# A change to a kernel

A Trainium2 kernel in raw Bass. Each change is traced through the code before it is run; then its result is given, and at the end why.

## The inputs

From the reference program:

~~~python
kernel_name = 'mk_audio_tower_d2_tok_audfeat512_r4_ba1c73'
~~~

The reference program's inputs, by name, type and shape:

~~~text
x: float32 [32, 750, 64]
L0_tok_W: float32 [1024, 128]
L0_tok_b: float32 [128]
L0_tok_gamma: float32 [128]
L0_tok_beta: float32 [128]
L0_attn_A_log: float32 [128, 16]
L0_attn_ln_gamma: float32 [128]
L0_attn_ln_beta: float32 [128]
L0_attn_delta_W: float32 [128, 1]
L0_attn_delta_b: float32 [1]
L0_attn_B_W: float32 [128, 2048]
L0_attn_B_b: float32 [2048]
L0_attn_C_W: float32 [128, 2048]
L0_attn_C_b: float32 [2048]
L0_attn_D_W: float32 [128, 128]
L0_attn_D_b: float32 [128]
L0_attn_D_scale: float32 [128]
L0_attn_key_W: float32 [128, 64]
L0_attn_key_b: float32 [64]
L0_attn_recall_W: float32 [64, 128]
L0_attn_recall_b: float32 [128]
L0_attn_gate_W: float32 [128, 1]
L0_attn_gate_b: float32 [1]
L0_attn_M: float32 [64, 64]
L0_ffn_w_gating: float32 [128, 6]
L0_ffn_gamma: float32 [128]
L0_ffn_w1: float32 [6, 128, 512]
L0_ffn_w2: float32 [6, 512, 128]
L1_attn_qkv_w: float32 [384, 128]
L1_attn_qkv_b: float32 [384]
L1_attn_rpb: float32 [16, 13]
L1_attn_proj_w: float32 [128, 128]
L1_attn_proj_b: float32 [128]
L1_ffn_router_w: float32 [11, 128]
L1_ffn_W1: float32 [6, 128, 341]
L1_ffn_b1: float32 [6, 341]
L1_ffn_W2: float32 [6, 341, 128]
L1_ffn_b2: float32 [6, 128]
~~~

## The kernel

This version passes the check below. Parts that the changes do not touch are left out, as marked.

~~~python
import math
from contextlib import ExitStack
import concourse.bass as bass
from concourse import mybir
def audio_tower(nc, t, out):
    f32 = mybir.dt.float32
    f32r = mybir.dt.float32r
    ALU = mybir.AluOpType
    ACT = mybir.ActivationFunctionType
    AX = mybir.AxisListType.X
    B, L, D = out.shape
    CB = 4
    NCH = B // CB
    NP = NCH // 2
    CT = CB * L
    TOK = B * L
    G = L + 1
    NS = 16
    NE = 6
# ... lines 20 to 27 stand in the diff
    NPART = 11
    LG0 = 400
# ... lines 30 to 33 left out
    SCALE = float(D // HEADS) ** -0.5
# ... lines 35 to 37 left out
    names = [("tok_b", 1), ("ln_gamma", 1), ("ln_beta", 1), ("D_b", 1), ("D_scale", 1),
             ("recall_b", 1), ("ffn_gamma", 1), ("qkv_b", 3), ("A_log", NS), ("B_b", NS),
             ("C_b", NS), ("b1", 2 * NE), ("delta_b", 1), ("gate_b", 1)]
# ... lines 41 to 45 left out
    with ctx:
        def sb(name, shape, dt=f32):
            return ctx.enter_context(nc.sbuf_tensor("s_" + name, shape, dt))
        def sem(name):
            return ctx.enter_context(nc.semaphore(name))
        xfm = sb("xfm", [128, TOK])
        xnfm = sb("xnfm", [128, TOK])
        H = sb("H", [L, B, D])
        cols = sb("cols", [128, NCOL])
        rows = sb("rows", [128, 4, D])
        ident = sb("ident", [128, 128])
        wprep = sb("wprep", [128, 6, 128])
# ... lines 58 to 84 left out
        psum = ctx.enter_context(nc.psum_tensor("psum", [128, 8, 512], f32))
# ... lines 86 to 94 left out
        def take(*shape, parts=128):
            n = 1
            for s in shape:
                n *= s
            view = R[0:parts, taken[0]:taken[0] + n]
            taken[0] += n
            assert taken[0] <= R_COLS
            if len(shape) > 1:
                ax = "abcd"[:len(shape)]
                view = view.rearrange("p (" + " ".join(ax) + ") -> p " + " ".join(ax),
                                      **{x: s for x, s in zip(ax, shape)})
            return view
        def bank(b, parts=128, n=CT):
            return psum[0:parts, b, 0:n]
# ... lines 109 to 119 left out
        def wait_apart(eng, s, value):
            eng.wait_ge(s, value)
            if not isinstance(value, int):
                eng.sem_inc(apart, 1)
        class Tally:
            def __init__(self, eng, s):
                self.eng, self.sem, self.base, self.n = eng, s, 0, 0
            def add(self, ins):
                self.n += 1
                return ins.then_inc(self.sem, 1)
            def wait(self, apart=False):
                (wait_apart(self.eng, self.sem, self.base + self.n) if apart
                 else self.eng.wait_ge(self.sem, self.base + self.n))
# ... lines 133 to 139 left out
        def stage_end(eng, k):
            eng.drain().then_inc(stage_done, 1)
            eng.wait_ge(stage_done, 4 * (k - 2))
        def fm(tile, c):
            return tile[:, bass.ds(c * CT, CT)]
        def seqs(tile, c):
            return tile[:, bass.ds(c * CB, CB), :]
        def col(name, k=0):
            return cols[:, at[name] + k:at[name] + k + 1]
# ... lines 149 to 157 left out
        def norm_stats(dve, nm, step, src, u, two=False):
# ... lines 159 to 191 left out
        def norm_second(act, nm, u, c, keep=None):
# ... lines 193 to 195 left out
            for j in range(CB):
                dst = xs1[:, u, j, :]
                if keep is not None:
                    dst = keep[:, bass.ds(c * CB + j, 1), :].rearrange("p a d -> p (a d)")
# ... lines 200 to 212 left out
        def norm_copies(act, nm, u, c, banks, scale=None, bias=None, dst=xfm, hi=None):
            for w in range(nm.n):
# ... lines 215 to 220 left out
                else:
                    act.activation(fm(hi, c), bank(b), ACT.Identity, scale=scale, bias=bias)
                    ins = act.activation(fm(xnfm, c), bank(b), ACT.Identity, scale=scale, bias=bias)
# ... lines 224 to 227 left out
        y_fm = take(2, CT)
# ... lines 229 to 250 left out
        ea = take(TOK)
        ra = take(2, TOK)
# ... lines 253 to 262 stand in the diff
        part = sb("part", [128, 2, NH])
        mean = sb("mean", [128, 2])
        skip_b = sb("skip_b", [128, 1])
# ... lines 266 to 275 left out
        last_read, y_summed = sem("last_read"), sem("y_summed")
        fresh()
        Y = xnfm
        sig = take(2, CT)
        cF = take(2, CT)
        lgx = take(2, CT)
# ... lines 282 to 293 left out
        r1 = take(B, parts=L)
        r2 = take(B, parts=L)
        r3 = take(B, parts=L)
# ... lines 297 to 304 left out
        before = take(L, parts=L)
# ... lines 306 to 323 left out
        tile_e = sb("tile_e", [1, NTILE], mybir.dt.int32)
# ... lines 325 to 346 left out
        fresh()
        hid = take(2, HT, TS)
# ... lines 349 to 355 stand in the diff
        w_proj = take(D)
        sel = take(K, 2 * HEADS)
# ... lines 358 to 367 stand in the diff
        ones4 = take(D, parts=CB)
        assert d_end <= W_AT and taken[0] == W_AT + W_COLS
        fresh()
        qkv = take(2, 3, CT)
        prod = take(K, CT)
        S_fm = take(CT, parts=OH)
        P_tm = take(2, CB, OH, parts=L)
        P_hi, P_lo = (x[0:OH, 2 * CT:4 * CT].rearrange("p (u t) -> p u t", u=2) for x in (xn_hi, xn_lo))
        spread_r = xn_hi[0:OH, 4 * CT:4 * CT + K * D].rearrange("p (o d) -> p o d", o=K)
        spread_ready, P_hi_ready = sem("spread_ready"), sem("P_hi_ready")
        pv = take(2, CT)
        pv_t = take(2, CT)
        mx = take(2, CB, HEADS, parts=L)
        sm = take(2, CB, HEADS, parts=L)
# ... lines 382 to 384 left out
        qkv_mm, qkv_ready = sem("qkv_mm"), sem("qkv_ready")
        prod_r, S_mm, S_ready = sem("at_prod"), sem("S_mm"), sem("S_ready")
        ST_ready, sub_done, exp_done, P_ready = sem("ST_ready"), sem("sub_done"), sem("exp_done"), sem("P_ready")
        PT_ready, P_fm_ready = sem("PT_ready"), sem("P_fm_ready")
# ... lines 389 to 394 stand in the diff
        srep = take(CB)
        z = take(8, 16, parts=CB)
# ... lines 397 to 401 left out
        ewp = take(NE, NPART, parts=CB)
        ewr = take(NE, parts=CB)
        ewd = take(NE, CB, parts=CB)
        ew = take(NE, CB)
# ... lines 406 to 411 left out
        srep_ready, lgt_mm, rt_max, rt_exp = sem("srep_ready"), sem("lgt_mm"), sem("rt_max"), sem("rt_exp")
        wc_ready, wcT_mm, wcT_ready = sem("wc_ready"), sem("wcT_mm"), sem("wcT_ready")
# ... lines 414 to 428 stand in the diff
        @block.sync
        def _(sp):
# ... lines 431 to 442 left out
            sp.dma_start(smallw[:, 0:NE + NPART], t["smallw"]).then_inc(wload, 16)
# ... lines 444 to 460 left out
            sp.wait_ge(last_read, NH)
            for dst, name in ((token, "token"), (before, "before"), (first_n, "first_n"),
                              (rest, "rest"), (sign, "sign"), (thr, "thr"), (tile_no, "tile_no"),
                              (tile_at, "tile_at"), (tile_rest, "tile_rest")):
                sp.dma_start(dst, t[name]).then_inc(rt_const, 16)
            sp.wait_ge(skip_mm, NH)
            sp.dma_start(w2, t["w2"]).then_inc(w2_ready, 16)
# ... lines 468 to 474 stand in the diff
            x_at = [sp.alloc_register("x_at0"), sp.alloc_register("x_at1")]
# ... lines 476 to 498 left out
            for c in range(NCH):
                if c >= 2:
                    sp.wait_ge(og_ready[c % 2], 16 * (c // 2))
                sp.dma_start(seqs(OG, c), y_rows[c * CT:(c + 1) * CT].rearrange("(b l) d -> l b d", l=L))\
# ... lines 503 to 519 left out
        def _(pool):
# ... lines 521 to 591 left out
            for n in range(NTILE):
                pool.wait_ge(id_ready, 2 + n + 1)
                pool.wait_ge(ot_ready, n + 3)
                pool.indirect_dma_start(y_rows, bass.IndirectOffsetOnAxis(ap=ids[:, n:n + 1], axis=0),
# ... lines 596 to 599 left out
            def add_expert(f, e):
                if not 0 <= f < NCH:
# ... lines 602 to 611 stand in the diff
                u = 1 - c % 2
                pool.wait_ge(nE.var_ready, c + 1)
# ... lines 614 to 622 left out
            def projection_bias(c):
                pool.wait_ge(nE.xs_ready, c + 1)
                h = seqs(H, c)
                pool.tensor_tensor(h, h, rows[0:L, 2:3, :].to_broadcast([L, CB, D]), ALU.add).then_inc(bias_added, 1)
# ... lines 627 to 636 left out
                        after_second()
            step.add(pool.memset(euler, math.e))
# ... lines 639 to 645 stand in the diff
                    rstd_e(c + 1)
                add_expert(c - 2, 0)
                add_expert(c - 2, 1)
                if 1 <= c <= NCH:
                    rstd_f(c - 1)
# ... lines 651 to 656 stand in the diff
                    second_share(c - 1)
            stage_end(pool, 5)
        @block.scalar
        def _(act):
# ... lines 661 to 665 left out
            act.sem_inc(y_fm_ready, 2)
            act.sem_inc(nA.xT_free, 2)
            def load_table(func, k):
                act.activation(unused[:, k:k + 1], ident[:, 0:1], func)
            def bias_copy(c):
# ... lines 671 to 673 left out
                act.activation(y_fm[:, u], bank(u), ACT.Identity, bias=col("tok_b"), scale=1.0)\
                    .then_inc(y_fm_ready, 1)
            def embed_norm(c):
# ... lines 677 to 680 left out
                for j in range(CB):
                    ins = act.activation(yn[:, u, j, :], bank_tm(2 + u)[:, j, :], ACT.Identity,
                                         scale=rstd0[:, u, j:j + 1], bias=nmr0[:, u, j:j + 1])
                ins.then_inc(yT_free, 1)
            def softplus(c):
                d = dl[:, 1 + c * CT:1 + c * CT + CT]
# ... lines 687 to 689 left out
                act.activation(d, d, ACT.Ln, bias=1.0, scale=1.0).then_inc(delta_act, 1)
            def weights_hi(i, s):
                act.wait_ge(wBC_ready, 16 * i + 16)
                act.activation(w_hi[:, s], wBC[:, :, :, :], ACT.Copy).then_inc(w_hi_ready, 1)
# ... lines 694 to 701 left out
            act.sem_inc(nA.xs1_ready, 2)
# ... lines 703 to 723 left out
            act.sem_inc(bc_free, NH)
# ... lines 725 to 752 left out
            def silus(i, us=(0, 1), first=False):
                for u in us:
                    n = i * 2 + u
                    act.wait_ge(prod_ready, n + 1)
                    for h in range(NH):
                        wait_apart(act, bc_mm, n * 2 * NH + h + 1)
                        act.activation(group(bufB, u, h), psum[:, h * HB:(h + 1) * HB, 0:CT], ACT.Silu,
                                       bias=cols[:, bass.ds(n + at["B_b"], 1)], scale=1.0,
# ... lines 761 to 763 left out
                    for h in range(NH):
                        wait_apart(act, bc_mm, n * 2 * NH + NH + h + 1)
                        act.activation(group(bufC, u, h), psum[:, h * HB:(h + 1) * HB, 0:CT], ACT.Silu,
                                       bias=cols[:, bass.ds(n + at["C_b"], 1)], scale=1.0).then_inc(bc_free, 1)
# ... lines 768 to 791 left out
            act.sem_inc(nC.xT_free, 2)
# ... lines 793 to 802 left out
            act.sem_inc(nC.xs1_ready, 2)
# ... lines 804 to 817 left out
            act.sem_inc(hid_ready, 2)
            act.sem_inc(ot_ready, 2)
# ... lines 820 to 824 left out
            def rows_out(t, u, stored=None):
# ... lines 826 to 828 left out
                act.activation(ot[:, u], psum[:, 6 + u, 0:D], ACT.Copy).then_inc(ot_ready, 1)
# ... lines 830 to 842 left out
            act.sem_inc(nE.xT_free, 2)
            act.mul(qb, col("qkv_b"), SCALE).then_inc(qb_ready, 1)
            act.wait_ge(qb_ready, 1)
            def normed_e(c):
# ... lines 847 to 849 left out
                for j in range(CB):
                    ins = act.activation(xs[:, u, j, :], H[:, c * CB + j, :], ACT.Identity,
                                         scale=rstd[:, u, j:j + 1], bias=nmr[:, u, j:j + 1])
# ... lines 853 to 855 left out
            act.sem_inc(nF.xT_free, 2)
            act.sem_inc(f_free, 2)
            def gelus(f, lo, hi):
                if not 0 <= f < NCH:
# ... lines 860 to 872 stand in the diff
                    act.activation(qkv[:, c % 2, k], bank(b), ACT.Identity,
                                   bias=qb if k == 0 else col("qkv_b", k),
                                   scale=SCALE if k == 0 else 1.0).then_inc(qkv_ready, 1)
            def scores_out(c):
                act.wait_ge(S_mm, 4 * (c + 1))
                act.activation(S_fm, bank(3, OH), ACT.Copy).then_inc(S_ready, 1)
            def exponential(c):
# ... lines 880 to 884 left out
                load_table(ACT.Gelu, 1)
            def shares_out(c):
                act.wait_ge(PT_ready, c + 1)
                act.activation(P_hi[:, c % 2], bank(3, OH), ACT.Copy).then_inc(P_hi_ready, 1)
            for c in range(NCH + 2):
                if c < NCH:
                    qkv_out(c)
                if c == 0:
# ... lines 893 to 911 stand in the diff
            step = Tally(dve, dve_step)
            dve.wait_ge(wload, N_PREP)
            dve.wait_ge(cols_ready, 16)
            step.add(dve.tensor_tensor(w_D[:, :], wprep[:, 0, :], rows[:, 3, :], ALU.mult))
            step.add(dve.tensor_tensor(skip_b[:, 0:1], col("D_b"), col("D_scale"), ALU.mult))
# ... lines 917 to 928 left out
            def row(k):
                return rows[0:L, k:k + 1, :].to_broadcast([L, CB, D])
# ... lines 931 to 977 left out
            def memory_bias():
                dve.wait_ge(prep_mm, 2)
                step.add(dve.tensor_copy(w_mem[:, :], psum[:, 7, 0:D]))
                dve.tensor_tensor(mem_b[:, :], psum[:, 7, D:D + 1], col("recall_b"), ALU.add).then_inc(prep_read, 1)
# ... lines 982 to 1010 left out
            dve.sem_inc(th_free, 2)
            dve.sem_inc(ea_free, 1)
            dve.sem_inc(ra_free, 2)
            dve.sem_inc(prod_ready, 2)
# ... lines 1015 to 1037 left out
            def last_read_out():
# ... lines 1039 to 1041 left out
                for h in range(NH):
                    a, b = h * HB * CT, (h + 1) * HB * CT
                    dve.scalar_tensor_tensor(bufC[:, 1, a:b], bufB[:, 1, a:b], A_c[:, n:n + 1], bufC[:, 1, a:b],
                                             ALU.mult, ALU.mult).then_inc(last_read, 1)
# ... lines 1046 to 1082 left out
            dve.wait_ge(last_read, NH)
            dve.sem_inc(hm_free, 2)
            dve.sem_inc(cT_free, 2)
            dve.sem_inc(lg_free, 2)
            def memory_read(c):
# ... lines 1088 to 1094 left out
                dve.sem_inc(hm_free, 1)
                dve.tensor_tensor(cF[:, u], cF[:, u], fm(Y, c), ALU.add).then_inc(cF_ready, 1)
            def stream_sum(c):
# ... lines 1098 to 1102 left out
                dve.sem_inc(cT_free, 1)
# ... lines 1104 to 1119 left out
            def choose(i):
# ... lines 1121 to 1127 left out
                dve.sem_inc(lg_free, 2)
# ... lines 1129 to 1138 left out
            def place(i):
# ... lines 1140 to 1148 left out
                dve.tensor_copy(slot[0:L, bass.ds(i * BP, BP)], r2[:, 0:BP]).then_inc(slot_ready, 1)
# ... lines 1150 to 1154 left out
            dve.sem_inc(ones_ready, 1)
# ... lines 1156 to 1191 left out
            dve.tensor_tensor(lg, lg, by_seq(r1, B), ALU.subtract).then_inc(rt_a, 1)
# ... lines 1193 to 1199 left out
            step.add(dve.reciprocal(r4, r2))
            step.wait()
            tt(r1, r1, r4, ALU.mult)
            tt(r3, r3, r4, ALU.mult)
            tt(r3, r3, r1, ALU.add)
            step.add(dve.tensor_scalar(r3, r3, 1e-9, None, ALU.add))
            step.wait()
            step.add(dve.reciprocal(r3, r3))
            step.wait()
            tt(gate[:, :], r1, r3, ALU.mult)
            stage_end(dve, 3)
            dve.sem_inc(id_ready, 2)
            def tile_in(t, u):
# ... lines 1213 to 1215 left out
                dve.tensor_scalar(xeT[:, u], psum[:, u, 0:TS], col("ffn_gamma"), None, ALU.mult).then_inc(xeT_ready, 1)
# ... lines 1217 to 1227 left out
                step.wait()
                norm_stats(dve, nE, step, seqs(H, c), 1 - c % 2)
# ... lines 1230 to 1237 stand in the diff
            def per_head(x):
                return x.rearrange("p j (h o) -> p j h o", o=1).to_broadcast([L, CB, HEADS, K])
            def windowed(u, o, other, k, op_out):
# ... lines 1241 to 1244 left out
                for lo, at_k in ((0, o), (E1, L - K + o)):
                    yield (o3[:, :, lo:lo + E0], q3[:, :, lo:lo + E0],
                           k3[:, :, at_k:at_k + 1].to_broadcast([128, CB, E0]))
            N = slice(0, NPART)
# ... lines 1249 to 1256 left out
            def red(o, a, op):
                step.add(dve.tensor_reduce(o, a, AX, op))
# ... lines 1259 to 1262 left out
                red(s1[7], zz[7], ALU.max)
                ts(one, zz[7], s1[7], None, ALU.is_equal)
# ... lines 1265 to 1276 stand in the diff
                dve.wait_ge(fT_ready, g + 1)
                dve.wait_ge(out_done[g % 2], 16 * (g // 2 + 1))
# ... lines 1279 to 1286 left out
            def score_products(c):
                dve.wait_ge(qkv_ready, c * 3 + 2)
                q3, k3 = (qkv[:, c % 2, k].rearrange("p (j l) -> p j l", j=CB) for k in (0, 1))
                p4 = prod.rearrange("p o (j l) -> p o j l", j=CB)
                for lo, w0 in ((0, 0), (E1, L - K)):
                    dve.tensor_tensor(
                        p4[:, :, :, lo:lo + E0],
                        q3[:, :, lo:lo + E0].rearrange("p (o j) l -> p o j l", o=1).to_broadcast([D, K, CB, E0]),
                        k3[:, :, w0:w0 + K].rearrange("p j (o l) -> p o j l", l=1).to_broadcast([D, K, CB, E0]),
# ... lines 1296 to 1329 left out
            def shares_rest(c):
                dve.wait_ge(P_hi_ready, c + 1)
                dve.tensor_tensor(P_lo[:, c % 2], bank(3, OH), P_hi[:, c % 2].bitcast(f32), ALU.subtract)\
                    .then_inc(P_fm_ready, 1)
            def router_largest(f):
                dve.wait_ge(lgt_mm, f + 1)
                sums = psum[0:CB, 5, 448:448 + NPART]
# ... lines 1337 to 1339 left out
            def router_rest(f):
                step.add(dve.scalar_tensor_tensor(zz[3], zz[2], -3e38, zz[0], ALU.mult, ALU.add))
                step.wait()
                dve.tensor_reduce(s1[3], zz[3], AX, ALU.max).then_inc(rt_max, 1)
# ... lines 1344 to 1346 left out
            def router_weights(f):
# ... lines 1348 to 1353 left out
                tt(ewp, pwT, zz[5].rearrange("p (o k) -> p o k", o=1).to_broadcast([CB, NE, NPART]), ALU.mult)
# ... lines 1355 to 1358 left out
                dve.tensor_tensor(ewd, diag, ewr.rearrange("p (e o) -> p e o", o=1).to_broadcast([CB, NE, CB]),
                                  ALU.mult).then_inc(wc_ready, 1)
            def expert_weights(f):
# ... lines 1362 to 1370 stand in the diff
                dve.wait_ge(pb_mm, c * K + o + 1)
                if o >= 3:
                    dve.wait_ge(pv_add, c * (K - 1) + o - 2)
                dst_t = pv[:, c % 2] if o == 0 else pv_t[:, o % 2]
                for dst, a, b in windowed(c % 2, o, bank(6 + o % 2), 2, dst_t):
                    ins = dve.tensor_tensor(dst, a, b, ALU.mult)
                ins.then_inc(pb_free, 1)
            first_experts(0)
            for c in range(NCH + 2):
                f, att = c - 1, c < NCH
# ... lines 1381 to 1386 stand in the diff
                    first_experts(c + 1)
                if att:
                    score_products(c)
                if c == 0:
                    dve.wait_ge(v1_hi_ready, 1)
                    dve.tensor_tensor(v1_lo[:, :, :], v1, v1_hi[:, :, :].bitcast(f32), ALU.subtract).then_inc(v1_split, 1)
# ... lines 1393 to 1395 left out
                weigh_expert(f - 1, 2)
                if att:
                    scores_less_max(c)
                weigh_expert(f - 1, 3)
                if att:
                    shares(c)
                if tail:
# ... lines 1403 to 1408 stand in the diff
                    if att:
                        offset(c, o)
# ... lines 1411 to 1423 stand in the diff
                        router_weights(f)
            store_last()
            stage_end(dve, 5)
        @block.tensor
        def _(pe):
            pe.sem_inc(y_mm, 2)
            pe.sem_inc(yT_ready, 2)
            pe.sem_inc(nA.xT_ready, 4)
            pe.sem_inc(yT_free, 2)
            def embed(c, lo, hi):
# ... lines 1434 to 1439 left out
                for n in range(lo, hi):
# ... lines 1441 to 1443 left out
                    ins = pe.matmul(bank(u).rearrange("p (b l) -> p b l", b=CB), w_emb[:, j, h, :],
# ... lines 1445 to 1454 left out
            def delta(c):
                pe.wait_ge(nA.xT_free, 2 + 2 * c + 2)
                pe.wait_ge(delta_read, c + 1)
                pe.matmul(bank(6 + c % 2), wprep[:, 1, :], fm(xnfm, c), start=True, stop=True).then_inc(delta_mm, 1)
# ... lines 1459 to 1461 left out
            pe.sem_inc(delta_read, 2)
# ... lines 1463 to 1521 left out
            for h in range(NH):
                pe.wait_ge(last_read, h + 1)
# ... lines 1524 to 1526 left out
            pe.sem_inc(cT_ready, 2)
            pe.sem_inc(nC.xT_ready, 2)
            def read_memory(c):
# ... lines 1530 to 1537 left out
                pe.matmul(bank(2 + u), wprep[:, 2, :], fm(Y, c), start=True, stop=True).then_inc(hm_mm, 1)
# ... lines 1539 to 1554 left out
            pe.sem_inc(lg_mm, 2)
# ... lines 1556 to 1623 left out
            for s in (xT_mm, h_mm, o_mm):
                pe.sem_inc(s, 2)
# ... lines 1626 to 1646 left out
            def keep_busy(n):
                for _ in range(n):
                    pe.matmul(bank(2), w_proj, w_qkv.rearrange("p k d -> p (k d)")[:, 0:CT], start=True, stop=True)
# ... lines 1650 to 1653 left out
            pe.wait_ge(og_ready[0], 16)
            keep_busy(6)
# ... lines 1656 to 1688 stand in the diff
                    ins = pe.transpose(bank_tm(7)[:, j, :], facc[:, j * L:(j + 1) * L], ident[:, :])
# ... lines 1690 to 1700 stand in the diff
            def qkv_of(c):
                pe.wait_ge(nE.xT_free, c + 3)
                if c:
                    pe.wait_ge(pb_free, c * K)
                for k, b in enumerate((6, 7, 3)):
                    pe.matmul(bank(b), w_qkv[:, k, :], fm(xfm, c), start=True, stop=True).then_inc(qkv_mm, 1)
            def project(c):
                if c + 1 < NCH:
                    pe.wait_ge(qkv_ready, (c + 1) * 3 + 1)
# ... lines 1710 to 1715 left out
            def quarter(q):
                return psum[32 * q:min(32 * q + 32, OH), 3, 0:CT]
            def scores(c):
                pe.wait_ge(qkv_ready, c * 3 + 3)
                for q in range(4):
                    m = min(32, OH - 32 * q)
                    pe.matmul(quarter(q), rpb_w[:, 32 * q:32 * q + m], posc, start=True, stop=False)
                for o in range(K):
                    m = min(32, OH - 32 * (o % 4))
# ... lines 1725 to 1733 left out
            def shares_fm(c):
                pe.wait_ge(P_ready, c + 1)
                for j in range(CB):
                    ins = pe.transpose(psum[0:OH, 3, j * L:(j + 1) * L], P_tm[:, c % 2, j], ident[0:L, 0:L])
                ins.then_inc(PT_ready, 1)
            def spread_out(c, o):
# ... lines 1740 to 1745 left out
                elif o == 1:
# ... lines 1747 to 1750 left out
                pe.matmul(bank(6 + o % 2), spread_r[:, o, :], P_lo[:, c % 2], start=True, stop=False)
                pe.matmul(bank(6 + o % 2), spread_r[:, o, :], P_hi[:, c % 2], start=False, stop=True).then_inc(pb_mm, 1)
            def router_logits(f):
                pe.wait_ge(srep_ready, f + 1)
                pe.matmul(psum[0:CB, 5, 448:448 + NPART], srep, smallw[:, NE:NE + NPART], start=True, stop=True)\
# ... lines 1756 to 1760 left out
            for c in range(NCH + 2):
                f, att = c - 1, c < NCH
# ... lines 1763 to 1785 stand in the diff
                    pe.wait_ge(wF_ready, 8 * 16)
                    pe.wait_ge(v1_split, 1)
                for o in range(K):
# ... lines 1789 to 1795 stand in the diff
                        router_logits(f)
# ... lines 1797 to 1806 stand in the diff
    import numpy as np
    import concourse.bacc as bacc
    from concourse.bass_utils import run_bass_kernel_spmd
    a = {k: np.asarray(v) for k, v in inp.items()}
    B, S, C = a["x"].shape
    L = (S - 16) // 8 + 1
    G, D, CB, NS, NE, K, HEADS = L + 1, 128, 4, 16, 6, 7, 16
    f = np.float32
    def c_(x):
        return np.ascontiguousarray(x)
    t = {}
    x = a["x"][:, :G * 8].reshape(B // CB, CB, G, 512).transpose(0, 3, 1, 2)
    t["xg"] = c_(x.reshape(B // CB, 4, 128, CB * G).transpose(0, 2, 1, 3))
    w = a["L0_tok_W"].reshape(C, 2, 8, D).transpose(2, 0, 1, 3).reshape(4, 128, 2, D)
    t["w_emb"] = c_(w.transpose(1, 0, 2, 3))
    one = lambda k: a[k].reshape(D, 1)
    b1 = a["L1_ffn_b1"]
    t["cols"] = c_(np.concatenate([
        one("L0_tok_b"), one("L0_attn_ln_gamma"), one("L0_attn_ln_beta"), one("L0_attn_D_b"),
        one("L0_attn_D_scale"), one("L0_attn_recall_b"), one("L0_ffn_gamma"),
        a["L1_attn_qkv_b"].reshape(3, D).T, a["L0_attn_A_log"], a["L0_attn_B_b"].reshape(D, NS),
        a["L0_attn_C_b"].reshape(D, NS), b1[:, :2 * D].reshape(NE * 2, D).T,
        np.broadcast_to(a["L0_attn_delta_b"].reshape(1, 1), (D, 1)),
        np.broadcast_to(a["L0_attn_gate_b"].reshape(1, 1), (D, 1))], axis=1))
    t["rows"] = c_(np.broadcast_to(np.stack([a["L0_tok_gamma"], a["L0_tok_beta"], a["L1_attn_proj_b"],
                                             a["L0_attn_D_scale"]])[None], (128, 4, D)))
    t["ident"] = np.eye(128, dtype=f)
    t["w_full"] = c_(np.stack([a["L0_attn_D_W"], np.broadcast_to(a["L0_attn_delta_W"], (D, D)),
                               np.broadcast_to(a["L0_attn_gate_W"], (D, D))], axis=1))
# ... lines 1836 to 1861 left out
    t["sign"] = c_(np.broadcast_to(s.astype(f)[None], (L, NE)))
    t["thr"] = (first_n[:, None] + 128 * np.arange(NTHR)[None]).astype(f)[None]
    t["tile_no"] = np.arange(NTILE).astype(f)[None]
    t["tile_at"] = (np.where(s > 0, low, low + RX - 128)[None] - empty[:, None]
                    + 128 * s[None] * np.arange(NTILE)[:, None]).astype(f)[None]
# ... lines 1867 to 1870 left out
    bw = a["L0_attn_B_W"].reshape(D, D, NS).transpose(2, 0, 1)
    cw = a["L0_attn_C_W"].reshape(D, D, NS).transpose(2, 0, 1)
    t["wBC"] = c_(np.stack([bw, cw], axis=2).reshape(NS // 2, 2, D, 2, D).transpose(0, 2, 1, 3, 4))
    t["w1"] = c_(a["L0_ffn_w1"].transpose(1, 0, 2))
    t["w2"] = c_(a["L0_ffn_w2"].reshape(NE, 4, D, D).transpose(2, 0, 1, 3))
    t["w_qkv"] = c_(a["L1_attn_qkv_w"].reshape(3, D, D).transpose(2, 0, 1))
    t["w_proj"] = c_(a["L1_attn_proj_w"].T)
    head = np.arange(D) // (D // HEADS)
    sel = np.zeros((D, K, 2 * HEADS), f)
    spread = np.zeros((K * HEADS, K, D), f)
    rpb_w = np.zeros((K, K * HEADS), f)
    for o in range(K):
        at_o = 2 * HEADS * (o % 4) + HEADS * (o // 4)
        sel[np.arange(D), o, HEADS * (o // 4) + head] = 1
        spread[at_o + head, o, np.arange(D)] = 1
        for c in range(K):
            rpb_w[c, at_o:at_o + HEADS] = a["L1_attn_rpb"][:, c + o]
    t["sel"], t["spread"], t["rpb_w"] = sel, spread, rpb_w
    pos = np.arange(L)
# ... lines 1890 to 1899 stand in the diff
    pw = np.zeros((11, NE), f)
    for i, p in enumerate(parts):
        for j, q in enumerate(p):
            pw[i, j] = q / 6
    t["pwT"] = c_(np.broadcast_to(pw.T[None], (CB, NE, 11)))
    t["diag"] = c_(np.broadcast_to(np.eye(CB, dtype=f)[:, None, :], (CB, NE, CB)))
# ... lines 1906 to 1908 left out
    aps = {k: nc.dram_tensor("in_" + k, v.shape, f32, kind="ExternalInput").ap() for k, v in t.items()}
# ... lines 1910 to 1913 left out
~~~

## The check

Each version is built for the chip and then run in the instruction-level simulator with its race detector on. The run must end, and the outputs must be finite and agree with the reference within bounds. A version can fail by a data race, a semaphore race, a deadlock, NaN or inf, wrong values, a read of memory that it has not written, or a refusal by the build. The simulator fills memory that was never written with NaN and refuses most reads of bytes that still belong to an earlier tile.

## Change 1, to the kernel above

~~~diff
--- before.py
+++ after.py
@@ -20,8 +20,10 @@
     HID = 512
     HT = HID // D
     FF = 341
-    FT = 3
-    FR = FF - 2 * D
+    FT = 2
+    NR = -(-NE * (FF - FT * D) // D)
+    NU = NE + 1
+    NT1 = NE * FT + NR
     K = 7
     HEADS = 16
     OH = K * HEADS
@@ -253,10 +255,10 @@
         dl = take(1 + TOK)
         wBC = sb("wBC", [128, 2, 2, D])
         NPAIR = NS // 2
-        split_hi = sb("split_hi", [128, NE * FF], f32r)
-        split_lo = sb("split_lo", [128, NE * FF], f32r)
+        split_hi = sb("split_hi", [128, NT1 * D], f32r)
+        split_lo = sb("split_lo", [128, NT1 * D], f32r)
         w_hi, w_lo = (x[:, 0:8 * D].rearrange("p (s u k d) -> p s u k d", s=2, u=2, k=2) for x in (split_hi, split_lo))
-        v1_hi, v1_lo = (x[:, :].rearrange("p (e f) -> p e f", e=NE) for x in (split_hi, split_lo))
+        v1_hi, v1_lo = (x[:, :].rearrange("p (n f) -> p n f", n=NT1) for x in (split_hi, split_lo))
         xn_hi = sb("xn_hi", [128, TOK], f32r)
         xn_lo = sb("xn_lo", [128, TOK], f32r)
         w_hi_ready, w_split, x_split = sem("w_hi_ready"), sem("w_split"), sem("x_split")
@@ -349,7 +351,7 @@
         assert taken[0] <= 6 * CT
         taken[0] = R_COLS - B * D
         OG = take(B, D, parts=L)
-        W_COLS = 3 * D + D + K * 2 * HEADS + K * D + OH + CT + NE * FF + 3 * NE * D + NE + NE + NE * NPART + NE * CB + D
+        W_COLS = 3 * D + D + K * 2 * HEADS + K * D + OH + CT + 2 * NT1 * D + NR + NR * NE + NE + NE * NPART + NE * CB + D
         W_AT = R_COLS - B * D - W_COLS
         taken[0] = W_AT
         w_qkv = take(3, D)
@@ -358,10 +360,10 @@
         spread = take(K, D, parts=OH)
         rpb_w = take(OH, parts=K)
         posc = take(CT, parts=K)
-        v1 = take(NE, FF)
-        v2 = take(NE, 2, D)
-        v2b = take(NE, D, parts=FR)
-        b1b = take(NE, parts=FR)
+        v1 = take(NT1, D)
+        v2 = take(NT1, D)
+        b1r = take(NR)
+        rmask = take(NR, NE)
         b2T = take(NE)
         pwT = take(NE, NPART, parts=CB)
         diag = take(NE, CB, parts=CB)
@@ -389,6 +391,9 @@
         pb_mm, pb_free = sem("pb_mm"), sem("pb_free")
         proj_mm = sem("proj_mm")
         fh = take(3, FT, CT)
+        fr = take(NR, CT)
+        wr = take(NR, CB)
+        wrt = take(NR, CB, NE)
         facc = take(CT)
         ftmp = take(2, CT)
         fo = take(2, CB, D, parts=L)
@@ -414,15 +419,25 @@
         ew_mm, ewT_ready, bb_mm, ew_ready = sem("ew_mm"), sem("ewT_ready"), sem("bb_mm"), sem("ew_ready")
         pv_add = sem("pv_add")
         facc_add = sem("facc_add")
+        fr_weighed, fr_out = sem("fr_weighed"), sem("fr_out")
         f_mm, f_free = sem("f_mm"), sem("f_free")
         fo_mm, fo_free = sem("fo_mm"), sem("fo_free")
         fT_ready, out_ready = sem("fT_ready"), sem("out_ready")
         out_done = [sem("out_done0"), sem("out_done1")]
         FFN = ([(1, e, j) for e in (0, 1, 2) for j in range(FT)]
                + [(2, e, j) for e in (0, 1) for j in range(FT)]
-               + [(1, e, j) for e in (3, 4) for j in range(FT)] + [(2, e, j) for e in (2, 3) for j in range(FT)]
-               + [(1, 5, 0), (1, 5, 1)] + [(2, 4, j) for j in range(FT)] + [(1, 5, 2)]
-               + [(2, 5, j) for j in range(FT)])
+               + [(1, 3, 0), (1, 3, 1)] + [(1, NE, r) for r in range(NR)]
+               + [(1, 4, 0), (1, 4, 1)] + [(2, e, j) for e in (2, 3) for j in range(FT)]
+               + [(1, 5, 0), (1, 5, 1)] + [(2, e, j) for e in (4, 5) for j in range(FT)]
+               + [(2, NE, r) for r in range(NR)])
+        ORDER1 = [(e, j) for layer, e, j in FFN if layer == 1]
+        def tile_no1(f, e, j):
+            return f * NT1 + ORDER1.index((e, j))
+        def unit_out(eng, f, e):
+            if e == NE:
+                eng.wait_ge(fr_out, f + 1)
+            else:
+                eng.wait_ge(fo_free, f * NE + e + 1)
         NF = len(FFN)
         LAST = (7, 6, 5, 3)
         block = ctx.enter_context(nc.Block())
@@ -468,7 +483,7 @@
             for dst, name in ((w_qkv, "w_qkv"), (w_proj, "w_proj"), (sel, "sel"), (spread, "spread"),
                               (rpb_w, "rpb_w"), (posc, "posc")):
                 sp.dma_start(dst, t[name]).then_inc(wE_ready, 16)
-            for dst, name in ((v1, "v1"), (v2, "v2"), (v2b, "v2b"), (b1b, "b1b"), (b2T, "b2T"), (pwT, "pwT"),
+            for dst, name in ((v1, "v1"), (v2, "v2"), (b1r, "b1r"), (rmask, "rmask"), (b2T, "b2T"), (pwT, "pwT"),
                               (diag, "diag"), (ones4, "ones4")):
                 sp.dma_start(dst, t[name]).then_inc(wF_ready, 16)
             sp.wait_ge(tile_ready, 2)
@@ -602,10 +617,10 @@
                     return
                 if e == 0 and f:
                     pool.wait_ge(fT_ready, f)
-                pool.wait_ge(fo_free, f * NE + e + 3)
+                unit_out(pool, f, e)
                 if e:
-                    pool.wait_ge(facc_add, f * NE + e + 2)
-                a3, t3 = (x.rearrange("p (j l) -> p j l", j=CB) for x in (facc, ftmp[:, e % 2]))
+                    pool.wait_ge(facc_add, f * NU + e)
+                a3, t3 = (x.rearrange("p (j l) -> p j l", j=CB) for x in (facc, ftmp[:, (f * NU + e) % 2]))
                 other = bb.rearrange("p (j o) -> p j o", o=1).to_broadcast([D, CB, L]) if e == 0 else a3
                 pool.tensor_tensor(a3, t3, other, ALU.add).then_inc(facc_add, 1)
             def rstd_e(c):
@@ -639,7 +654,7 @@
             step.wait()
             rstd_e(0)
             for c in range(NCH + 2):
-                add_expert(c - 3, 5)
+                add_expert(c - 3, NE)
                 if 1 <= c <= NCH:
                     projection_bias(c - 1)
                 if c + 1 < NCH:
@@ -651,6 +666,7 @@
                 add_expert(c - 2, 2)
                 add_expert(c - 2, 3)
                 add_expert(c - 2, 4)
+                add_expert(c - 2, 5)
                 if c < NCH:
                     weighted_sum(c, lambda: second_share(c - 1) if c else None)
                 elif c == NCH:
@@ -860,13 +876,27 @@
                     return
                 for layer, e, j in FFN[lo:hi]:
                     if layer == 1:
-                        kk = D if j < 2 else FR
+                        i = tile_no1(f, e, j)
                         if j == 0:
-                            act.wait_ge(fo_mm, f * NE + e + 1)
-                        act.wait_ge(f_mm, (f * NE + e) * FT + j + 1)
-                        act.activation(fh[0:kk, e % 3, j], bank(j % 2 if e % 2 == 0 else (j + 1) % 2, kk), ACT.Gelu,
-                                       bias=col("b1", 2 * e + j) if j < 2 else b1b[:, e:e + 1], scale=1.0)\
+                            if e == NE:
+                                last_read = (f - 1) * NU + NE + 1
+                            elif e < 3:
+                                last_read = (f - 1) * NU + e + 4
+                            else:
+                                last_read = f * NU + e - 2
+                            if last_read > 0:
+                                act.wait_ge(fo_mm, last_read)
+                        act.wait_ge(f_mm, i + 1)
+                        act.activation(fr[:, j] if e == NE else fh[:, e % 3, j], bank(i % 2), ACT.Gelu,
+                                       bias=b1r[:, j:j + 1] if e == NE else col("b1", 2 * e + j), scale=1.0)\
                             .then_inc(f_free, 1)
+            def rest_out(f):
+                if not 0 <= f < NCH:
+                    return
+                g = f * NU + NE
+                act.wait_ge(fo_mm, g + 1)
+                act.wait_ge(facc_add, g - 1)
+                act.activation(ftmp[:, g % 2], bank((2, 4)[g % 2]), ACT.Copy).then_inc(fr_out, 1)
             def qkv_out(c):
                 for k, b in enumerate((6, 7, 3)):
                     act.wait_ge(qkv_mm, c * 3 + k + 1)
@@ -893,19 +923,20 @@
                     act.wait_ge(wF_ready, 8 * 16)
                     act.activation(spread_r, spread, ACT.Copy).then_inc(spread_ready, 1)
                     act.activation(v1_hi[:, :, :], v1, ACT.Copy).then_inc(v1_hi_ready, 1)
-                gelus(c - 2, 18, 21)
+                gelus(c - 2, 16, 18)
                 if c < NCH:
                     scores_out(c)
                     exponential(c)
-                gelus(c - 2, 27, 33)
+                gelus(c - 2, 22, 24)
                 if c < NCH:
                     shares_out(c)
                 if 1 <= c <= NCH:
                     norm_copies(act, nF, (c - 1) % 2, c - 1, (5, 5), dst=xnfm, hi=xn_hi)
-                gelus(c - 1, 0, 9)
+                rest_out(c - 2)
+                gelus(c - 1, 0, 12)
                 if c + 1 < NCH:
                     norm_copies(act, nE, c % 2, c + 1, (7, 7))
-                gelus(c - 1, 15, 18)
+                gelus(c - 1, 12, 16)
             stage_end(act, 5)
         @block.vector
         def _(dve):
@@ -1230,8 +1261,6 @@
             def normed_f(c):
                 dve.wait_ge(nF.rstd_ready, c + 1)
                 norm_apply(dve, nF, c % 2, c)
-            dve.sem_inc(fo_free, 2)
-            dve.sem_inc(facc_add, 2)
             for u in range(2):
                 dve.sem_inc(out_done[u], 16)
             E0, E1 = K // 2, L - K // 2
@@ -1265,12 +1294,21 @@
             def weigh_expert(f, e):
                 if not 0 <= f < NCH:
                     return
-                dve.wait_ge(facc_add, f * NE + e + 1)
-                dve.wait_ge(fo_mm, f * NE + e + 4)
+                g = f * NU + e
+                if g >= 2:
+                    dve.wait_ge(facc_add, g - 1)
+                dve.wait_ge(fo_mm, g + 1)
                 w = ew[:, e].rearrange("p (j o) -> p j o", o=1).to_broadcast([D, CB, L])
-                dve.tensor_tensor(ftmp[:, e % 2].rearrange("p (j l) -> p j l", j=CB),
-                                  bank((2, 4)[e % 2]).rearrange("p (j l) -> p j l", j=CB), w, ALU.mult)\
+                dve.tensor_tensor(ftmp[:, g % 2].rearrange("p (j l) -> p j l", j=CB),
+                                  bank((2, 4)[g % 2]).rearrange("p (j l) -> p j l", j=CB), w, ALU.mult)\
                     .then_inc(fo_free, 1)
+            def weigh_rest(f):
+                if not 0 <= f < NCH:
+                    return
+                dve.wait_ge(f_free, 2 + tile_no1(f, NE, NR - 1) + 1)
+                r3 = fr.rearrange("p r (j l) -> p (r j) l", j=CB)
+                w = wr.rearrange("p r (j o) -> p (r j) o", o=1).to_broadcast([D, NR * CB, L])
+                dve.tensor_tensor(r3, r3, w, ALU.mult).then_inc(fr_weighed, 1)
             def store_chunk(g):
                 if not 0 <= g < NCH:
                     return
@@ -1362,9 +1400,13 @@
                 dve.wait_ge(ew_mm, f + 1)
                 step.add(dve.tensor_copy(ew, psum[:, 5, 464:464 + NE * CB].rearrange("p (e b) -> p e b", e=NE)))
                 step.wait()
+                step.add(dve.tensor_tensor(
+                    wrt, rmask.rearrange("p r (o e) -> p r o e", o=1).to_broadcast([D, NR, CB, NE]),
+                    ew.rearrange("p e (o b) -> p o b e", o=1).to_broadcast([D, NR, CB, NE]), ALU.mult))
                 step.add(dve.tensor_tensor(ewb, ew, b2T.rearrange("p (e o) -> p e o", o=1).to_broadcast([D, NE, CB]),
                                            ALU.mult))
                 step.wait()
+                step.add(dve.tensor_reduce(wr, wrt, AX, ALU.add))
                 dve.tensor_reduce(bb, ewb.rearrange("p e b -> p b e"), AX, ALU.add).then_inc(ew_ready, 1)
                 dve.wait_ge(ew_ready, f + 1)
             def offset(c, o):
@@ -1381,6 +1423,8 @@
                 tail = 0 <= f < NCH
                 if 0 <= f - 1:
                     expert_weights(f - 1)
+                    if not att:
+                        weigh_rest(f - 1)
                 weigh_expert(f - 1, 0)
                 weigh_expert(f - 1, 1)
                 if c + 1 < NCH:
@@ -1403,6 +1447,9 @@
                     normed_f(f)
                 if att:
                     shares_rest(c)
+                weigh_expert(f - 1, 4)
+                if att:
+                    weigh_rest(f - 1)
                 if tail:
                     split_stream(f)
                 for o in range(K):
@@ -1411,13 +1458,12 @@
                     if o == 0:
                         if tail:
                             stream_sums(f)
-                        weigh_expert(f - 1, 4)
+                        weigh_expert(f - 1, 5)
                     if o == 1 and tail:
                         router_largest(f)
                     if o == 2 and tail:
                         router_rest(f)
                     if o == 3:
-                        weigh_expert(f - 1, 5)
                         if tail:
                             router_second(f)
                     if o == 5 and tail:
@@ -1656,33 +1702,38 @@
             pe.sem_inc(nE.xT_ready, 2)
             norm_transposes(pe, nE, 1, 0, (7, 7))
             pe.sem_inc(nF.xT_ready, 2)
-            pe.sem_inc(fo_mm, 3)
             def ffn(f, lo, hi):
                 if not 0 <= f < NCH:
                     return
                 for layer, e, j in FFN[lo:hi]:
-                    kk = D if j < 2 else FR
+                    n = FT * e + j
                     if layer == 1:
                         if (e, j) == (0, 0):
                             pe.wait_ge(xf_split, f + 1)
-                        pe.wait_ge(f_free, (f * NE + e) * FT + j + 1)
-                        o = bank(j % 2 if e % 2 == 0 else (j + 1) % 2, kk)
-                        w_hi_, w_lo_ = v1_hi[:, e, j * D:j * D + kk], v1_lo[:, e, j * D:j * D + kk]
-                        pe.matmul(o, w_hi_, fm(xn_lo, f % 2), start=True, stop=False)
-                        pe.matmul(o, w_lo_, fm(xn_hi, f % 2), start=False, stop=False)
-                        pe.matmul(o, w_hi_, fm(xn_hi, f % 2), start=False, stop=True).then_inc(f_mm, 1)
+                        i = tile_no1(f, e, j)
+                        pe.wait_ge(f_free, i + 1)
+                        o = bank(i % 2)
+                        pe.matmul(o, v1_hi[:, n], fm(xn_lo, f % 2), start=True, stop=False)
+                        pe.matmul(o, v1_lo[:, n], fm(xn_hi, f % 2), start=False, stop=False)
+                        pe.matmul(o, v1_hi[:, n], fm(xn_hi, f % 2), start=False, stop=True).then_inc(f_mm, 1)
                     else:
+                        g = f * NU + e
+                        tiles = NR if e == NE else FT
                         if j == 0:
-                            pe.wait_ge(fo_free, f * NE + e + 1)
-                            pe.wait_ge(f_free, 2 + (f * NE + e) * FT + FT)
-                        w = v2[:, e, j, :] if j < 2 else v2b[:, e, :]
-                        ins = pe.matmul(bank((2, 4)[e % 2]), w, fh[0:kk, e % 3, j], start=(j == 0), stop=(j == FT - 1))
-                        if j == FT - 1:
+                            if g >= 2:
+                                unit_out(pe, (g - 2) // NU, (g - 2) % NU)
+                            if e == NE:
+                                pe.wait_ge(fr_weighed, f + 1)
+                            else:
+                                pe.wait_ge(f_free, 2 + tile_no1(f, e, FT - 1) + 1)
+                        ins = pe.matmul(bank((2, 4)[g % 2]), v2[:, n], fr[:, j] if e == NE else fh[:, e % 3, j],
+                                        start=(j == 0), stop=(j == tiles - 1))
+                        if j == tiles - 1:
                             ins.then_inc(fo_mm, 1)
             def result_tm(g):
                 if not 0 <= g < NCH:
                     return
-                pe.wait_ge(facc_add, g * NE + NE + 2)
+                pe.wait_ge(facc_add, (g + 1) * NU)
                 if g:
                     pe.wait_ge(out_ready, g)
                 for j in range(CB):
@@ -1690,11 +1741,11 @@
                 ins.then_inc(fT_ready, 1)
             def result_last():
                 g = NCH - 1
-                pe.wait_ge(facc_add, g * NE + NE + 1)
+                pe.wait_ge(facc_add, g * NU + NE)
                 pe.wait_ge(out_ready, g)
                 for j in range(CB):
                     pe.matmul(psum[0:L, LAST[j], 0:D], facc[:, j * L:(j + 1) * L], ident[:, :], start=True, stop=False)
-                pe.wait_ge(fo_free, 2 + NCH * NE)
+                pe.wait_ge(fr_out, NCH)
                 for j in range(CB):
                     pe.matmul(psum[0:L, LAST[j], 0:D], ftmp[:, 1, j * L:(j + 1) * L], ident[:, :],
                               start=False, stop=True).then_inc(fT_ready, 1)
@@ -1763,23 +1814,23 @@
                 tail = 0 <= f < NCH
                 if att:
                     qkv_of(c)
-                ffn(f - 1, 18, 20)
+                ffn(f - 1, 16, 18)
                 if tail:
                     project(f)
-                ffn(f - 1, 20, 21)
+                ffn(f - 1, 18, 19)
                 result_tm(c - 3)
-                ffn(f - 1, 21, 22)
+                ffn(f - 1, 19, 20)
                 if att:
                     scores(c)
-                ffn(f - 1, 22, 24)
+                ffn(f - 1, 20, 22)
                 if att:
                     scores_tm(c)
                 if c < 2:
                     keep_busy(5)
-                ffn(f - 1, 24, 33)
+                ffn(f - 1, 22, 26)
                 if att:
                     shares_fm(c)
-                ffn(f - 1, 33, 35)
+                ffn(f - 1, 26, 28)
                 if tail:
                     norm_transposes(pe, nF, f % 2, f, (5, 5))
                 if c == 1:
@@ -1789,7 +1840,7 @@
                     if att:
                         spread_out(c, o)
                     if o == 0:
-                        ffn(f - 1, 35, NF)
+                        ffn(f - 1, 28, NF)
                     else:
                         ffn(f, 2 * o - 2, 2 * o)
                     if o == 1 and tail:
@@ -1797,10 +1848,10 @@
                 if c + 1 < NCH:
                     pe.wait_ge(pb_free, c * K + K - 1)
                     norm_transposes(pe, nE, c % 2, c + 1, (7, 7))
-                ffn(f, 12, 15)
+                ffn(f, 12, 14)
                 if tail:
                     router_spread(f)
-                ffn(f, 15, 18)
+                ffn(f, 14, 16)
             result_last()
             stage_end(pe, 5)
 def kernel(**inp):
@@ -1890,10 +1941,19 @@
     first = np.clip(pos - K // 2, 0, L - K) - pos + K - 1
     t["posc"] = c_(np.tile((first[None] == np.arange(K)[:, None]).astype(f), (1, CB)))
     v = a["L1_ffn_W1"]
-    t["v1"] = c_(v.transpose(1, 0, 2))
-    t["v2"] = c_(a["L1_ffn_W2"][:, :2 * D].reshape(NE, 2, D, D).transpose(2, 0, 1, 3))
-    t["v2b"] = c_(a["L1_ffn_W2"][:, 2 * D:].transpose(1, 0, 2))
-    t["b1b"] = c_(b1[:, 2 * D:].T)
+    FREST = v.shape[2] - 2 * D
+    NR = -(-NE * FREST // D)
+    lie = np.arange(NE * FREST)
+    r1, r2, rb = np.zeros((D, NR * D), f), np.zeros((NR * D, D), f), np.zeros(NR * D, f)
+    r1[:, lie] = v[:, :, 2 * D:].transpose(1, 0, 2).reshape(D, -1)
+    r2[lie] = a["L1_ffn_W2"][:, 2 * D:].reshape(-1, D)
+    rb[lie] = b1[:, 2 * D:].reshape(-1)
+    rmask = np.zeros((NR * D, NE), f)
+    rmask[lie, lie // FREST] = 1
+    t["v1"] = c_(np.concatenate([v[:, :, :2 * D].transpose(1, 0, 2).reshape(D, -1), r1], axis=1).reshape(D, -1, D))
+    t["v2"] = c_(np.concatenate([a["L1_ffn_W2"][:, :2 * D].reshape(-1, D), r2]).reshape(-1, D, D).transpose(1, 0, 2))
+    t["b1r"] = c_(rb.reshape(NR, D).T)
+    t["rmask"] = c_(rmask.reshape(NR, D, NE).transpose(1, 0, 2))
     t["b2T"] = c_(a["L1_ffn_b2"].T)
     parts = [(6,), (5, 1), (4, 2), (4, 1, 1), (3, 3), (3, 2, 1), (3, 1, 1, 1), (2, 2, 2), (2, 2, 1, 1),
              (2, 1, 1, 1, 1), (1, 1, 1, 1, 1, 1)]
~~~

### Trace

1. Inventory in diff order.
- Constants: FT 3→2, NR, NU, NT1 added.
- `split_hi`/`split_lo` become NT1*D wide, with `v1_hi`/`v1_lo` views by tile.
- `W_COLS` and the weight takes change: v1, v2, b1r, rmask.
- New stage-5 buffers `fr`, `wr`, `wrt`.
- New semaphores `fr_weighed`, `fr_out`, and a new `FFN` order, `tile_no1`, `unit_out`.
- SP: the wF DMA list.
- Pool: `add_expert` waits, `ftmp` slot, seven units.
- ACT: gelu waits, `rest_out`, slice bounds.
- DVE: two credits removed; `weigh_expert`, `weigh_rest`, `wr` in `expert_weights`, call places.
- PE: one credit removed; `ffn`, `result_tm`, `result_last`, slices.
- Host: packed v1, v2, b1r, rmask.

2. Numbers. FF − 256 = 85 and 6·85 = 510, so `-(-510 // 128)` gives NR = 4, NU = 7, NT1 = 16. `FFN` by index: 0-5 experts 0,1,2 layer 1; 6-9 layer 2 of 0,1; 10-11 expert 3; 12-15 rest tiles; 16-17 expert 4; 18-21 layer 2 of 2,3; 22-23 expert 5; 24-27 layer 2 of 4,5; 28-31 rest layer 2. NF = 32.

3. Is every entry issued once? PE: o = 1..6 gives 0..12, then 12-14, 14-16, next trip 16-18, 18-19, 19-20, 20-22, 22-26, 26-28, 28-32. ACT: 0-12, 12-16, 16-18, 22-24, skipping only layer 2. Complete, and in the same layer-1 order on both.

4. Layer-1 banks. PE tile i waits `f_free >= i + 1`; with credit 2, this means gelu i−2 is complete. ACT reads `bank(i % 2)` after `f_mm >= i + 1`. The alternation continues across chunks: tile 16 uses bank 0 after tile 14 is read.

5. Could a gelu overwrite `fh` early? Unit g = 7f+e completes at fo_mm = g+1. Expert 0 of f follows expert 3 of f−1: needed 7(f−1)+4, and the code gives `(f - 1) * NU + e + 4`. Expert 3 follows expert 0: 7f+1, matching `f * NU + e - 2`. For `fr`, 7(f−1)+7 is waited. At f=0 the value for experts 0 to 2 and for `fr` is not positive and nothing earlier used the slot in this scheme. The local `last_read` lives inside `gelus` only and does not disturb the semaphore of that name.

6. Output banks 2 and 4, with removed credits. Unit g waits through `unit_out` for unit g−2. For g=7: unit 5 of f=0, fo_free ≥ 6. For g=8: unit 6, fr_out ≥ 1. For g=9: unit 0 of f=1, fo_free ≥ 7. fo_free counts only six per chunk, so `f * NE + e + 1` is right. Units 0 and 1 had credits before and have no predecessor now. `keep_busy` on bank 2 is PE's own and precedes idx 6 at c=1. The counts agree without the old credits.

7. `ftmp` and `facc`. Writer g requires facc_add ≥ g−1, meaning add g−2 is done. For rest unit 6 this is add 4; DVE unit 8 then requires add 6. Pool waits `f * NU + e` for its own former add. At e=0 the `fT_ready` wait covers PE's reading of `facc`. `result_tm` waits 7(g+1). Does anything race between ACT and DVE on one slot? Pool's add between them orders it.

8. Deadlock trip at a middle c (f−1 = c−2). Pool adds unit 6 of c−3 first, its `fr_out` coming from the former ACT trip. DVE weighs 0 and 1; the latter needs that add. PE idx 18 needs weigh 0, then `result_tm(c-3)` frees Pool's add 0. Idx 20 needs weigh 1. Weigh 2 needs add 0, weigh 3 needs add 1. PE unit 4 at 24 needs weigh 2 and gelu idx 17; this stands after `scores_tm`, while DVE's weigh 2 comes before `scores_less_max`. Unit 5 stands after `shares_fm`, by which time weigh 3 and gelus 22-23 can run. Is there a cycle? None appears in these trips.

9. The rest unit in that trip: DVE does `shares_rest`, weigh 4 (add 2, after Pool's `rstd_f`, whose result DVE already used in `normed_f`), `weigh_rest`, then `split_stream`. PE idx 28 comes after `spread_out(c, 0)` and needs weigh 4 and fr_weighed, both earlier on DVE. ACT `rest_out` needs add 4, fed by weigh 4. PE unit 1 of f at o=5 needs `fr_out`; `rest_out` precedes `gelus(c-1, 0, 12)`. Weigh 5 comes after `offset(c,0)` and before offset 3's `pv_add` wait, so Pool reaches `weighted_sum`. Closed for the printed waits.

10. `weigh_rest` operands. It waits f_free ≥ 2+16f+11+1, the fourth rest gelu. `fr` merges (r j) because CT = CB·L. `wr` is written by a `tensor_reduce`, then the `bb` reduce increments `ew_ready`, which DVE waits on. Is `wr` landed? The Trainium skill's PSUM page calls the VectorE queue strict FIFO, and the DVE page flags same-engine reads without a semaphore; here a later instruction's completion is waited, so the pipeline hazard is covered. `wrt` is read after `step.wait()`. Shapes [128,4,4,6] match on all three operands, three free dimensions.

11. The ends. At c = NCH and NCH+1, not `att`, `weigh_rest` moves behind `expert_weights` and is called once. `rest_out(NCH-1)` occurs at c=NCH+1. Pool never adds that last unit; `result_last` adds `ftmp[:, 1]` after `fr_out >= NCH`. With NCH even, as the `NP = NCH // 2` pairing suggests, g = 7(NCH−1)+6 is odd, slot 1 and bank 4, outside LAST (7,6,5,3).

12. Data. v1 tile `2e+j` matches n = FT·e+j, rest tiles 12-15 likewise. v2 rows are packed the same way, b1r reshapes to [128,4], rmask to [128,4,6]. Rows 510-511 have zero weights and bias, and gelu 0 times mask 0 is 0. The weighted rest contraction is linear and equals the sum over experts. Eight DMAs still meet `8 * 16`; DVE sees rmask through `v1_hi_ready`, which ACT raises after that wait.

13. Space. The weight takes equal the new `W_COLS`, 232 columns less than before. The stage-5 buffers grow by CT+112, and the bound line and R_COLS are left out; net growth is CT − 120 columns inside a region of unchanged size. The split tensors grow by two columns each. No total can be formed, so this remains the residual risk.

14. Weighing. No count, bank or order was found wrong. The riskiest access is ACT writing `ftmp` and reading the shared output bank in `rest_out`, closed by `act.wait_ge(facc_add, g - 1)` together with `unit_out`. The unseen upper limit of the stage-5 region is the remaining doubt. The forecast is that the version passes.

Verdict before the run: it passes the check (chance of passing: 82 in 100).

### Result

The version failed with a data race.

~~~text
PsumBankConflict: PSUM bank conflict (core 0): PE WRITE(psum) and the earlier Activation READ(psum) both use PSUM bank 7, partitions 0-31, and nothing orders them: the earlier instruction is Activation instruction #514 and engine PE is only synchronized with Activation instructions through #513.
Prior Instruction I-2179 : ACT Activation wait:S[qkv_mm]>=11 out=[dt.float32@s_R_set+1472:[[29441, 128], [1, 368]]] in=[dt.float32@psum_set+3584:[[4096, 128], [1, 368]], dt.float32@s_cols_set+8:[[72, 128], [1, 1]], 1, 0] func=ActivationFunctionType.Identity  update:S[qkv_ready]++1
Current Instruction I-6714 :  PE Matmult wait:S[facc_add]>=7 out=[dt.float32@psum_set+3584:[[4096, 92], [1, 128]]] in=[dt.float32@s_ident_set:[[128, 128], [1, 128]], dt.float32@s_R_set+11569:[[29441, 128], [1, 92]]] start_tensor_calc=True stop_tensor_calc=True is_transpose=True tile_size=(128, 128) tile_position=(0, 0) 
~~~

## Trying a fix

PE writes bank 7 with a transpose that waits `facc_add` >= 7, so this is `result_tm(0)`, issued in trip c = 3. The earlier Activation read waits `qkv_mm` >= 11 = 3*3 + 1 + 1: `qkv_out(3)` with k = 1, also bank 7. Before `result_tm`, `project(2)` waits `qkv_ready` >= 10, which covers only k = 0. In the old order, `ffn` entry 20 waited for gelu 18, which ACT ran after `qkv_out(c)`. The new `FFN` and slices 16-18 and 18-19 wait only for gelus of the former trip, so that hidden order is gone. A repair can make PE wait for the k = 1 read, `qkv_ready` >= 3c + 2. The wait belongs in `result_tm`, the writer; other printed bank 7 and 3 writers have later waits.

~~~diff
--- before.py
+++ after.py
@@ -1735,4 +1735,6 @@
                     return
                 pe.wait_ge(facc_add, (g + 1) * NU)
+                if g + 3 < NCH:
+                    pe.wait_ge(qkv_ready, (g + 3) * 3 + 2)
                 if g:
                     pe.wait_ge(out_ready, g)
~~~

For g = 0 the wait is `qkv_ready` >= 11, reached only after ACT has read bank 7. No credit on `qkv_ready` shows in the waits that use it. ACT's `qkv_out(c)` needs only `qkv_mm`, already issued by PE, so no cycle arises. For the last two trips there is no such read, and the guard skips the wait. No space changes. The remaining risk is a second lost ordering in left-out lines, such as those around bank 6 or 5. Chance of passing: 82 in 100.

The patched version passed the check.

The run confirms that the added wait removes the race; the patched version was not run on a chip. It cures the fault, keeps the packed FFN, and holds the transposes, with what PE issues after them, until ACT's bank 7 read is done. The try says the new slices "wait only for gelus of the former trip". Entry 18 also waits, through `unit_out`, for DVE's `weigh_expert(f - 1, 0)` of the same trip, which does not follow that read either.

## Why change 1 failed

The rule is in the message and in the Trainium skill's PSUM page: a TensorE write and a ScalarE read of one bank and quadrant must be ordered. Before the change, only the `f_free` wait of a layer-1 tile for banks 0 and 1 gave that order. On a chip an overlap raises `PSUM_COLLISION` and can return wrong data. An earlier transpose would overwrite the unread projection. Not run on a chip.

The trace in hindsight. Step 7 stopped short on `result_tm`: it said of it only "`result_tm` waits 7(g+1)", which orders `facc` but says nothing of the destination, `bank_tm(7)`. Step 4 recounted the `f_free` waits for banks 0 and 1 only and never asked what else they had ordered. Step 8 placed `result_tm(c-3)` after entry 18 and looked only for a cycle. Step 14's "No count, bank or order was found wrong" therefore rested on a bank never traced.

The printed `enumerate((6, 7, 3))`, the wait in `project`, and ACT's order of `qkv_out(c)` before its gelus show the gap. The patched version needed no other change, so the tile numbers of step 2 and the packing of step 12 were not at fault.

To carry over. When a pipeline's slices are moved or regrouped, recount for each PSUM bank reused between them which wait proves that the last reader finished. A semaphore wait of a moved matmul may have been the only order for a different bank's reader that stands earlier on the queue of the engine that raises that semaphore.
